# Cross-attention block with layer norms and block-quantised FP6 feed-forward layer

A Trainium2 kernel in raw Bass, and a series of changes to it. Each change is traced through the code, then its result is given.

Set-up splits the projection weights into scaled F16 high and low parts, quantises the FFN weights block by block to FP6 values, transposes them through PSUM and parks the results in DRAM. For each batch, token chunks are normalised, transposed and projected to keys, queries and values; eight attention units then run over 2048 context rows, with row maxima, exponentials on the scalar engine and row sums added partly by accumulating DMAs. A tail loop over `TT` = 8 token tiles applies the output projection, residual, second norm, FP6 quantisation and the FFN product. Many buffers are reused: `SUMS[4]` is the storage of `WD`, and `X1`, `XD` and `XDT` lie in `R` and `V`. Every engine runs its own stream, and explicit semaphores with cumulative counts order all hand-overs.

## The inputs

The reference program's inputs, by name, type and shape:

~~~text
x: float32 [8, 1024, 512]
ctx_1024: float32 [8, 2048, 512]
mask_BxS2_bf1: bool [8, 2048]
L0_xattn_Wq: float32 [512, 512]
L0_xattn_Wk: float32 [512, 512]
L0_xattn_Wv: float32 [512, 512]
L0_xattn_Wo: float32 [512, 512]
L0_xattn_bo: float32 [512]
L0_xattn_g1: float32 [512]
L0_xattn_b1: float32 [512]
L0_xattn_g2: float32 [512]
L0_xattn_b2: float32 [512]
L0_ffn_weight: float32 [512, 512]
L0_ffn_bias: float32 [512]
~~~

## The kernel

This version passes the check below. Parts that the changes do not touch are left out, as marked.

~~~python
from contextlib import ExitStack
import concourse.bass as bass
from concourse import mybir
F32, F16, F8, U8 = mybir.dt.float32, mybir.dt.float16, mybir.dt.float8e4, mybir.dt.uint8
ALU, ACT, AX = mybir.AluOpType, mybir.ActivationFunctionType, mybir.AxisListType
P = 128
def ds(start, n):
    return slice(start, start + n)
HALF = 512
EPS = 1e-5
MASK_K = MASK_Q = 60000.0
MAX_SCALE = 256.0
W_SCALE = 64.0
BLOCK = 32
FP6_MAX, SCALE_MIN = 7.5, 1e-30
FP8_STEP = 64.0
def apart(eng, mark):
    eng.sem_inc(mark, 1)
class Chain:
    def __init__(self, eng, sem, mark):
        self.eng, self.sem, self.mark, self.n = eng, sem, mark, 0
    def did(self, ins):
        ins.then_inc(self.sem, 1)
        self.n += 1
    def settle(self):
        self.eng.wait_ge(self.sem, self.n)
    def settle_apart(self):
        self.settle()
        apart(self.eng, self.mark)
def build(nc, x, ctx_in, mask, wqT, wkT, wvT, woT, bo, affine_in, w, wb, out):
    B, T, D = x.shape
    C = ctx_in.shape[1]
    H, HD = 16, D // 16
    CC = D // P
    G = H * HD // P
    J = P // HD
    assert (T, C, D, CC, G, J) == (1024, 2048, 512, 4, 4, 4)
    KT = C // P
    NU = 2 * G
    QT = HALF // P
    XCH, CCH = T // HALF, C // HALF
    NCH = XCH + CCH
    qk = lambda f: [("qk", f, i) for i in range(4)]
    vs = lambda f: [("v", f, i) for i in range(4)]
    FRONT = [p for f in range(NCH) for p in qk(f) + (vs(f) if XCH <= f < NCH - 2 else [])] + vs(NCH - 2) + vs(NCH - 1)
    PARTS = ((0, HD + 2, 2 * HD + 2), (2 * HD, 0, HD))
    MASK = (HD, 3 * HD)
    def piece(r, h):
        o, i = divmod(r, 4)
        return o // 2, 2 * (o % 2) + i // 2, 2 * h + i % 2
    HEAD = [(r, 0) for r in range(16)] + [(r, 1) for r in range(8, 16)]
    NHEAD = len(HEAD)
    DURING = dict(zip(FRONT[-16:], [3, 3, 3, 3] + [3, 3, 3, 3] + [0, 3, 3, 3] + [4, 4, 4, 3]))
    TURN_AFTER = FRONT[-2]
    CALLS_FIRST = XCH
    NEXT_AT = (2, T // P - 1)
    CALLS = CCH + T // P + len(NEXT_AT)
    def call_x1(b, i):
        return b * CALLS + CALLS_FIRST + CCH + i + 1 + (sum(a < i for a in NEXT_AT) if b + 1 < B else 0)
    call_next = lambda b, i: call_x1(b, i) + 1
    TURN_AT = 1
    NB = D // BLOCK
    RESIDUAL = ((0, 1), (1, 1), (2, 2), (4, 4))
    SCALE = float(HD) ** -0.5
    TT = T // P
    split_dram = nc.dram_tensor("weights_split", [P, 3 * CC * D], F32, kind="Internal").ap()
    wd_dram = nc.dram_tensor("ffn_weights_quantised", [P, CC * D], F32, kind="Internal").ap()
    wo_dram = nc.dram_tensor("out_weights_split", [P, CC * D], F32, kind="Internal").ap()
    levels = nc.dram_tensor("levels", [2, HALF], F16, kind="Internal").ap()
    mask_dram = nc.dram_tensor("mask_rows", [B, C], F16, kind="Internal").ap()
    nc.disable_value_cache = True
    with ExitStack() as es:
        sb = lambda name, shape, dt: es.enter_context(nc.sbuf_tensor(name, shape, dt))
        sem = lambda name: es.enter_context(nc.semaphore(name))
        KA = sb("keys_stacked", [P, H * C], F16)
        QA = sb("queries_stacked", [P, NU * J * HALF], F16)
        V = sb("values", [P, KT * D], F32)
        WO, WD = (sb(f"w{n}T", [P, CC, D], F32) for n in "od")
        W3 = sb("wkT_wvT_wqT", [P, 3 * CC * D], F32)
        split = lambda t: t.bitcast(F16).rearrange("p (s c d) -> p s c d", s=2, c=CC)
        WK, WV, WQ = (split(W3[:, CC * D * i:CC * D * i + CC * D]) for i in range(3))
        R = sb("region", [P, 8192], F32)
        T4 = [split(R[:, 2048 * i:2048 * i + 2048]) for i in range(2)]
        XB = [t.rearrange("p (n d) -> p n d", n=4) for t in (R[:, 4096:6144], V[:, 12 * D:16 * D], V[:, 8 * D:12 * D])]
        chunk_tokens = lambda c: XB[(0, 1, 2, 0, 1, 0)[c]]
        PR = [R[:, 2048 * i:2048 * i + 2048] for i in range(4)]
        SUMS = [W3[:, J * HALF * i:J * HALF * (i + 1)] for i in range(3)] + \
            [sb("sums3", [P, J * HALF], F32)[:, :]] + [w_[:, :, :].rearrange("p c d -> p (c d)") for w_ in (WD, WO)]
        KS = [t.bitcast(F16).rearrange("p (s g t) -> p s g t", s=2, g=G) for t in (R[:, 6144:8192], SUMS[3])]
        AO = QA[:, :].bitcast(F32)
        AO_UNIT = J * HALF // 2
        ao_part = lambda n, part: QA[:, ds(n * 2 * AO_UNIT + AO_UNIT + part * HALF, HALF)]
        WOS = WO[:, :, :].rearrange("p c d -> p (c d)")
        WOP = split(WOS)
        WO_FIRST = split(AO[:, 2 * AO_UNIT:4 * AO_UNIT])
        X1 = R[:, 0:4096].rearrange("p (i d) -> p i d", i=TT)
        XD = [V[:, D * i:D * i + D] for i in range(2)]
        XDT = [V[:, D * (2 + i):D * (3 + i)].bitcast(F16).rearrange("p (s c t) -> p s c t", s=2, c=CC) for i in range(2)]
        WDP = split(WD[:, :, :].rearrange("p c d -> p (c d)"))
        RL = sb("row_sums_inverse", [P, HALF], F32)
        TF = [RL[:, :], sb("tokens_full", [P, HALF], F32)[:, :]]
        TF_FIRST = [V[:, D * i:D * i + D] for i in (6, 7)]
        Y8 = [RL[:, P * i:P * i + P].bitcast(F8) for i in range(2)]
        bo_all, wb_all = V[:, 4 * D:5 * D], V[:, 5 * D:6 * D]
        ident = sb("ident", [P, P], F32)
        ones = sb("ones", [P, HD], F32)
        zeros = sb("zeros", [HD, P], F16)
        spare = sb("spare", [P, 4], F32)
# ... lines 109 to 124 left out
        PS = es.enter_context(nc.psum_tensor("banks", [P, 8, HALF], F32))
        MXB = [PS[:, 0:2, :], PS[:, 2:4, :]]
        bank = lambda c: PS[:, c, :]
        OB, LB = bank(6), bank(7)
        PJB = [OB, LB]
        LEAD = 4
        out_bank = lambda i: bank((0, 1, 6, 7)[i % LEAD])
        turn_bank = lambda n: PS[0:J * QT, 7 if n == NU - 1 else 4, 0:P]
        def wide(n, tile):
            return n == NU - 1 or n == NU - 2 and tile >= 9
# ... lines 135 to 147 left out
        def buffers(n):
            return [(0, 1, 2, 3, 4), (3, 1, 0, 2, 4), (2, 1, 3, 0, 4)][n % 3]
# ... lines 150 to 204 left out
        s_op = sem("out_projected")
        s_x1 = sem("x1_made")
        s_nz = sem("x1_normalised")
        s_fb = sem("x1_biased")
        s_qd = sem("quantised_small")
        s_xd = sem("quantised")
        s_rn = sem("x1_rstd_made")
        s_tt = sem("quantised_transposed")
        s_tc = sem("quantised_copied")
        s_tr = sem("quantised_low_part")
        s_ff = sem("ffn_done")
        s_y = sem("y_made")
        s_out = [sem(f"out_stored{i}") for i in range(2)]
        s_dve = sem("vector_chain")
        s_aparts = [sem(f"mark{i}") for i in range(3)]
        blk = es.enter_context(nc.Block())
        @blk.sync
        def _(e):
            x_chunks = lambda b: x[ds(b, 1)].rearrange("a (c n p) d -> p (a c) n d", p=P, n=4)
            def tokens(c, src):
                e.dma_start(chunk_tokens(c), src).then_inc(s_x[c % 3], 16)
            for i, src in enumerate((wkT, wvT, wqT)):
                e.dma_start(W3[:, CC * D * i:CC * D * i + CC * D].rearrange("p (c d) -> p c d", c=CC),
                            src.rearrange("(c p) n -> p c n", p=P)).then_inc(s_wf, 16)
            e.dma_start(XB[0], w.rearrange("(n p) c -> p n c", p=P)).then_inc(s_w, 16)
            e.dma_start(R[0:B, 0:C // 4].bitcast(U8), mask).then_inc(s_w, 16)
            e.dma_start(affine[:, :, :], affine_in).then_inc(s_w, 16)
            tokens(1, x_chunks(0)[:, 1])
            e.dma_start(WO[:, :, :], woT.rearrange("(c p) n -> p c n", p=P)).then_inc(s_wof, 16)
            e.wait_ge(s_wl, 3)
            e.dma_start(split_dram, V[:, 0:3 * CC * D]).then_inc(s_wd, 16)
            e.wait_ge(s_tt, 4)
            tokens(0, x_chunks(0)[:, 0])
            e.wait_ge(s_tr, 4)
            e.dma_start(wd_dram, SUMS[4]).then_inc(s_fs, 16)
            e.wait_ge(s_msk, 2)
            e.dma_start(mask_dram, R[0:B, 1024:1024 + C // 2].bitcast(F16)).then_inc(s_mdr, 16)
            e.wait_ge(s_cst, 2)
            e.dma_start(levels.rearrange("(a r) c -> a r c", a=1),
                        QA[0:1, 0:2 * HALF].rearrange("a (r c) -> a r c", r=2)).then_inc(s_mdr, 16)
            e.wait_ge(s_mdr, 32)
            for par in range(2):
                for a in range(H // 2):
# ... lines 248 to 251 left out
            def projection_weights():
                e.dma_start(W3[:, :], split_dram).then_inc(s_wr, 16)
# ... lines 254 to 259 left out
            for b in range(0, B):
                xb = x_chunks(b)
                def context_tokens(c, turned):
                    e.wait_ge(s_tp, b * (CC * NCH) + CC * (turned + 1))
                    tokens(c, context_chunks(b)[:, c - XCH])
# ... lines 265 to 307 left out
                for row, src in ((bo_all, bo), (wb_all, wb)):
                    e.dma_start(row, src.rearrange("(a n) -> a n", a=1).broadcast_to([P, D])).then_inc(s_xl[0], 16)
                e.wait_ge(s_pv, b * (NU * KT) + (NU - 1) * KT + 14 + 4)
                e.wait_ge(s_pr, 14 * (b * NU + NU) + 2)
                for h, (first, n) in enumerate(RESIDUAL):
                    e.dma_start(X1[:, ds(first, n), :], xb[:, first // 4, ds(first % 4, n), :]).then_inc(s_xl[h], 16)
                e.dma_start(SUMS[4], wd_dram).then_inc(s_fl, 16)
                e.wait_ge(s_pv, b * (NU * KT) + NU * KT + 4)
# ... lines 316 to 330 left out
        def _(e):
# ... lines 332 to 350 left out
            def rstd(count, var=ve, out=rs):
                e.wait_ge(s_ve, count)
                e.tensor_tensor(out[:, :], var[:, :], mhalf[:, 0:var.shape[1]], ALU.pow).then_inc(s_rs, 1)
# ... lines 354 to 356 left out
            for b in range(0, B):
# ... lines 358 to 378 left out
                for g in range(0, G):
                    for q in range(2):
                        n = b * NU + 2 * g + q
                        def pair(p, dst, halfway=None):
                            i = 2 * (p % 2)
                            for h in range(2):
                                half = ds(2 * HALF * h, 2 * HALF)
                                e.wait_ge(s_ex, n * (KT * J) + (2 * p + 1) * J + 2 * h + 4)
                                e.tensor_tensor(SUMS[dst][:, half], PR[i][:, half], PR[i + 1][:, half],
                                                ALU.add).then_inc(s_pr, 1)
                                if h == 0 and halfway:
                                    halfway()
# ... lines 391 to 393 left out
                        def merge(i, p, src):
                            e.wait_ge(s_pr, n * 14 + 2 + 2 * (p + 1))
                            if i > 0:
                                e.wait_ge(s_acc, (3 * n + i) * 16)
                            e.dma_start(SUMS[first], SUMS[src], accum_op=ALU.add).then_inc(s_acc, 16)
                        def merge_late(p, src):
                            e.wait_ge(s_pr, n * 14 + 2 + 2 * (p + 1))
                            e.dma_start(SUMS[second], SUMS[src], accum_op=ALU.add).then_inc(s_ac2, 16)
                        def merge_last():
                            e.wait_ge(s_ac2, (late - 1) * 16)
                            src = buffers(2 * g + q - 1)[2]
                            e.wait_ge(s_pr, n * 14 + 2)
                            e.dma_start(SUMS[second], SUMS[src], accum_op=ALU.add).then_inc(s_ac2, 16)
                        if end:
                            merge_last()
# ... lines 409 to 418 left out
                        def normalise():
                            e.wait_ge(s_inv, n - 1)
                            ao = AO[:, ds((2 * g + q - 2) * AO_UNIT, HALF)]
                            e.tensor_tensor(ao, ao, RL[:, :], ALU.mult).then_inc(s_an, 1)
                        e.wait_ge(s_pv, n * KT + 4 + (3 if g + q == 0 else 4))
                        pair(2, two, normalise if 2 * g + q >= 2 else None)
# ... lines 425 to 429 left out
                        if g + q == 0:
                            e.wait_ge(s_fs, 16)
                            if b > 0:
                                e.wait_ge(s_ff, b * TT)
                        pair(4, second)
                        e.wait_ge(s_acc, (3 * n + 1) * 16)
# ... lines 436 to 439 left out
                        if 2 * g + q < NU - 2:
                            if g + q > 0:
                                e.wait_ge(s_pv, n * KT + 4 + 5)
                            elif b > 0:
                                e.wait_ge(s_op, b * TT)
                            for h in range(2):
                                half = ds(2 * HALF * h, 2 * HALF)
                                e.wait_ge(s_ex, n * (KT * J) + 15 * J + 2 * h + 4)
                                e.tensor_tensor(SUMS[5][:, half], PR[2][:, half], PR[3][:, half],
                                                ALU.add).then_inc(s_pt, 1)
                def out_bias(i):
                    for h, (first, n) in enumerate(RESIDUAL):
                        if i == first:
                            e.wait_ge(s_xl[h], b * 48 + 48 if h == 0 else b * 16 + 16)
                    e.tensor_tensor(X1[:, i, :], X1[:, i, :], bo_all, ALU.add).then_inc(s_xb, 1)
                def x1_rstd(i):
                    var, out, shift = ve1[i % 2], rs1[i % 2], nb1[i % 2]
                    e.wait_ge(s_ve, call_x1(b, i))
                    if i >= 2:
                        e.wait_ge(s_nz, b * TT + i - 1)
                    e.tensor_tensor(out[:, :], var[:, :], mhalf[:, 0:1], ALU.pow).then_inc(s_rn, 1)
                    e.wait_ge(s_rn, b * TT + i + 1)
                    e.tensor_scalar(shift[:, :], mv1[i % 2][:, 0:1], out[:, :], -1.0,
                                    ALU.mult, ALU.mult).then_inc(s_rs, 1)
                def full_size(i):
                    e.wait_ge(s_qd, b * TT + i + 1)
                    e.tensor_tensor(XD[i % 2].rearrange("p (k e) -> p k e", e=BLOCK),
                                    Y8[i % 2].rearrange("p (k e) -> p k e", e=BLOCK),
                                    scale64[i % 2][:, :].rearrange("p (k o) -> p k o", o=1)
                                    .broadcast_to([P, NB, BLOCK]), ALU.mult).then_inc(s_xd, 1)
                out_bias(0)
                out_bias(1)
                for i in range(TT + 1):
                    if i < TT:
                        x1_rstd(i)
                    if i > 0:
                        full_size(i - 1)
                        e.tensor_tensor(X1[:, i - 1, :], X1[:, i - 1, :], wb_all, ALU.add).then_inc(s_fb, 1)
                    if i + 2 < TT:
                        out_bias(i + 2)
                    if i == NEXT_AT[0] and b + 1 < B:
                        next_rstd(0)
                if b + 1 < B:
                    low_tokens(b + 1, 0, TF_FIRST, halfway=lambda: next_rstd(1))
        @blk.vector
        def _(e):
            ch = Chain(e, s_dve, s_aparts[2])
            sums_turned = TF[1].rearrange("p (k e) -> p k e", e=HD)
            def norm_stats(tiles, stats, mean_var, var, twice=False):
# ... lines 489 to 496 left out
                if twice:
                    e.tensor_scalar(var, mean_var[:, :, 1], 1 + EPS, EPS * EPS, ALU.mult, ALU.add).then_inc(s_ve, 1)
                else:
                    e.tensor_scalar(var, mean_var[:, :, 1], EPS, None, ALU.add).then_inc(s_ve, 1)
            def centre(dst, src, mean, rstd):
                return e.tensor_scalar(dst, src, mean, rstd, ALU.subtract, ALU.mult)
            def token_stats(c, b, call):
                e.wait_ge(s_x[c % 3], b * (NCH // 3 * 16) + c // 3 * 16 + 16)
                if c >= XCH:
                    e.wait_ge(s_rs, call - 1)
                yield from norm_stats([chunk_tokens(c)[:, i, :] for i in range(4)], stats, mv, ve[:, :], c < XCH)
            def norm(c, b, call):
                tiles = [chunk_tokens(c)[:, i, :] for i in range(4)]
                twice = c < XCH
                yield from token_stats(c, b, call)
                yield
                e.wait_ge(s_rs, call)
                for i in range(4):
                    ins = centre(tiles[i], tiles[i], mv[:, i, 0:1], rs[:, i:i + 1])
                    if i == 1:
                        yield
                ins.then_inc(s_nx, 1)
            def fp6_small(t, y8, scale):
                tb = t.rearrange("p (k e) -> p k e", e=BLOCK)
                yb = y8.rearrange("p (k e) -> p k e", e=BLOCK)
# ... lines 522 to 532 left out
            def fp6(t):
                ch.did(fp6_small(t, Y8[0], scale64[0]))
                ch.settle_apart()
                tb, yb = (v.rearrange("p (k e) -> p k e", e=BLOCK) for v in (t, Y8[0]))
                return e.tensor_tensor(tb, yb, scale64[0][:, :].rearrange("p (k o) -> p k o", o=1)
                                       .broadcast_to([P, NB, BLOCK]), ALU.mult)
            e.wait_ge(s_wf, 48)
            for i in range(3):
                e.wait_ge(s_wh, i + 1)
                vi = split(V[:, CC * D * i:CC * D * (i + 1)])
                e.scalar_tensor_tensor(vi[:, 1, :, :].rearrange("p c d -> p (c d)"), W3[:, CC * D * i:CC * D * (i + 1)],
                                       W_SCALE, vi[:, 0, :, :].rearrange("p c d -> p (c d)"),
                                       ALU.mult, ALU.subtract).then_inc(s_wl, 1)
            e.wait_ge(s_w, 16 * 3)
            for n in range(4):
                fp6(XB[0][:, n, :]).then_inc(s_xd, 1)
            e.wait_ge(s_wof, 16)
            e.wait_ge(s_woh, 1)
            e.scalar_tensor_tensor(WO_FIRST[:, 1, :, :].rearrange("p c d -> p (c d)"), WOS, W_SCALE,
                                   WO_FIRST[:, 0, :, :].rearrange("p c d -> p (c d)"),
                                   ALU.mult, ALU.subtract).then_inc(s_wol, 1)
            for n in range(4):
                e.wait_ge(s_tc, n + 1)
                e.scalar_tensor_tensor(WDP[:, 1, :, n * P:n * P + P], PS[:, n, :].rearrange("p (c t) -> p c t", c=CC),
                                       W_SCALE, WDP[:, 0, :, n * P:n * P + P], ALU.mult, ALU.subtract).then_inc(s_tr, 1)
            def queries_tokens(b, calls):
                yield from norm(0, b, calls[0])
                yield
                yield from norm(1, b, calls[1])
            for _ in queries_tokens(0, (1, 2)):
                pass
            for b in range(B):
                def low_part(f, i):
                    j = FRONT.index(("qk", f, i))
                    e.wait_ge(s_k1, b * (NCH * G) + G * f + i + 1)
                    e.scalar_tensor_tensor(KS[f % 2][:, 1, i, :], PJB[j % 2], 1.0 / W_SCALE, KS[f % 2][:, 0, i, :],
                                           ALU.mult, ALU.subtract).then_inc(s_k2, 1)
                NH = 2 * J * QT * NU
                def reduce_half(idx, parity, buf, r, h):
                    e.wait_ge(s_mxf, b * NH + idx + 1)
                    a, t, c = piece(r, h)
                    e.tensor_reduce(mpart[:, buf, :, a, t, c], MXB[parity], AX.X, ALU.max).then_inc(s_mxd, 1)
                def max_row(idx, buf, r):
                    for h in range(2):
                        reduce_half(idx + h, h, buf, r, h)
                def maxima(buf, n, reduced):
                    e.wait_ge(s_mxd, b * NH + reduced + 2)
                    e.tensor_reduce(nmax[:, buf, :], mpart[:, buf].rearrange("p j a t c -> p (j a t) c"), AX.X, ALU.max, negate=True).then_inc(s_nm, 1)
                def unit(g, q, last):
# ... lines 582 to 584 left out
                    def invert_first(m):
                        e.wait_ge(s_on, m + 2)
                        ch.did(e.transpose(TF[1], RL[:, :]))
                        ch.settle()
                        ch.did(e.reciprocal(sums_turned[:, :, 0], sums_turned[:, :, 0]))
                    def invert_rest():
                        ch.settle()
                        e.transpose(RL[:, :].rearrange("p (k e) -> p k e", e=HD),
                                    sums_turned[:, :, 0:1].broadcast_to([P, HALF // HD, HD])).then_inc(s_inv, 1)
                    def normalise(m, n):
                        e.wait_ge(s_inv, m + 1)
                        ao = AO[:, ds(n * AO_UNIT, HALF)]
                        e.tensor_tensor(ao, ao, RL[:, :], ALU.mult).then_inc(s_an, 1)
                    def last_sums(m):
                        first, one, two, three, second = buffers(n)
                        late = b * (2 * NU - 2) + 2 * n
                        def made(t, h):
                            e.wait_ge(s_ex, m * (KT * J) + t * J + 2 * h + 4)
                        def pair(p, dst):
                            i = 2 * (p % 2)
                            for h in range(2):
                                half = ds(2 * HALF * h, 2 * HALF)
                                made(2 * p + 1, h)
                                e.tensor_tensor(SUMS[dst][:, half], PR[i][:, half], PR[i + 1][:, half],
                                                ALU.add).then_inc(s_pr, 1)
                        def add(t, last_of_pair):
                            for h in range(2):
                                half = ds(2 * HALF * h, 2 * HALF)
# ... lines 613 to 619 left out
                        def parts(u):
                            e.wait_ge(s_an, b * NU + u + 2)
                            ao = AO[:, ds(u * AO_UNIT, HALF)]
                            ch.did(e.tensor_copy(ao_part(u, 0), ao))
                            ch.settle()
                            e.tensor_tensor(ao_part(u, 1), ao, ao_part(u, 0), ALU.subtract).then_inc(s_al, 1)
                        e.wait_ge(s_pr, m * 14 + 2)
                        normalise(m - 2, n - 2)
# ... lines 628 to 699 left out
                def x1_sum(i):
                    e.wait_ge(s_op, b * TT + i + 1)
                    e.wait_ge(s_xb, b * TT + i + 1)
                    e.scalar_tensor_tensor(X1[:, i, :], out_bank(i), 1.0 / W_SCALE, X1[:, i, :],
                                           ALU.mult, ALU.add).then_inc(s_x1, 1)
                def x1_stats(i):
                    e.wait_ge(s_x1, b * TT + i + 1)
                    ch.did(e.bn_stats(stats1[:, 0, :], X1[:, i, :]))
                def x1_variance(i):
                    if i >= 2:
                        e.wait_ge(s_rs, call_x1(b, i - 2))
                        e.wait_ge(s_nz, b * TT + i - 1)
                    ch.settle()
                    ch.did(e.bn_aggr(mv1[i % 2][:, :], stats1[:, 0, :]))
                    ch.settle()
                    e.tensor_scalar(ve1[i % 2][:, :], mv1[i % 2][:, 1:2], EPS, None, ALU.add).then_inc(s_ve, 1)
                blocks = lambda t: t.rearrange("p (k e) -> p k e", e=BLOCK)
                def block_maxima(i):
                    e.wait_ge(s_nz, b * TT + i + 1)
                    ch.did(e.tensor_reduce(amax[:, :], blocks(XD[i % 2]), AX.X, ALU.max, apply_absolute_value=True))
                def block_scales(i):
                    if i >= 2:
                        e.wait_ge(s_xd, 4 + b * TT + i - 1)
                    ch.settle()
                    ch.did(e.tensor_scalar(scale64[i % 2][:, :], amax[:, :], FP8_STEP / FP6_MAX, FP8_STEP * SCALE_MIN,
                                           ALU.mult, ALU.max))
                def block_inverses(i):
                    ch.settle()
                    ch.did(e.reciprocal(inv64[:, :], scale64[i % 2][:, :]))
                def quantise(i):
                    ch.settle()
                    e.tensor_tensor(blocks(Y8[i % 2]), blocks(XD[i % 2]),
                                    inv64[:, :].rearrange("p (k o) -> p k o", o=1).broadcast_to([P, NB, BLOCK]),
                                    ALU.mult, saturate=False).then_inc(s_qd, 1)
                def y_tile(i):
                    e.wait_ge(s_ff, b * TT + i + 1)
                    e.wait_ge(s_fb, b * TT + i + 1)
                    e.scalar_tensor_tensor(X1[:, i, :], bank(4 + i % 2), 1.0 / W_SCALE, X1[:, i, :],
                                           ALU.mult, ALU.add).then_inc(s_y, 1)
                def turned_low(k):
                    e.wait_ge(s_tc, 4 + b * TT + k + 1)
                    e.tensor_tensor(XDT[k % 2][:, 1], bank(2 + k % 2).rearrange("p (c t) -> p c t", c=CC),
                                    XDT[k % 2][:, 0], ALU.subtract).then_inc(s_tr, 1)
                def last_part():
                    m = b * NU + NU - 1
                    e.wait_ge(s_an, m + 2)
                    e.wait_ge(s_lh, b + 1)
                    e.tensor_tensor(ao_part(NU - 1, 1), AO[:, ds((NU - 1) * AO_UNIT, HALF)], ao_part(NU - 1, 0),
                                    ALU.subtract).then_inc(s_ll, 1)
                for i in range(TT + 3):
                    new, old = i < TT, 1 <= i <= TT
                    if new:
# ... lines 752 to 756 left out
                    if old:
                        block_scales(i - 1)
                    if new:
                        x1_variance(i)
                    if old:
                        block_inverses(i - 1)
                        quantise(i - 1)
                    if i == 0:
                        last_part()
                    if 2 <= i <= TT + 1:
                        turned_low(i - 2)
                    if i == TT + 1:
                        for _ in parts[1]:
                            pass
                    if i >= 3:
                        y_tile(i - 3)
                    if 1 <= i <= NEXT_AT[0]:
                        next(parts[0], None)
        @blk.scalar
        def _(e):
            e.wait_ge(s_wf, 48)
            for i in range(3):
                vi = split(V[:, CC * D * i:CC * D * (i + 1)])
                e.activation(vi[:, 0, :, :].rearrange("p c d -> p (c d)"), W3[:, CC * D * i:CC * D * (i + 1)],
                             ACT.Copy, scale=W_SCALE).then_inc(s_wh, 1)
            for n in range(4):
                e.wait_ge(s_tt, n + 1)
                e.activation(WDP[:, 0, :, n * P:n * P + P], PS[:, n, :].rearrange("p (c t) -> p c t", c=CC),
                             ACT.Copy, scale=W_SCALE).then_inc(s_tc, 1)
            e.wait_ge(s_wof, 16)
            e.wait_ge(s_cst, 2)
            e.activation(WO_FIRST[:, 0, :, :].rearrange("p c d -> p (c d)"), WOS, ACT.Copy,
                         scale=W_SCALE).then_inc(s_woh, 1)
            e.wait_ge(s_mdr, 32)
            for b in range(0, B):
                def turned(b, c, buf, x_side, ccs=range(CC), full=TF, first_bank=4):
                    for cc in ccs:
                        k = CC * c + cc
                        e.wait_ge(s_tp, b * (CC * NCH) + k + 1)
                        if k >= 2:
                            e.wait_ge(s_tl, b * (CC * NCH) + k - 1)
                        for dst, done in ((full[cc % 2], s_tf), (T4[buf][:, 0, cc, :], s_te)):
                            e.activation(dst, bank(first_bank + cc % 2), ACT.Identity,
                                         bias=affine[:, 2 * x_side + 1, cc:cc + 1],
                                         scale=affine[:, 2 * x_side, cc:cc + 1]).then_inc(done, 1)
                def centred(c, first, n):
                    e.wait_ge(s_rs, call_next(b, NEXT_AT[c]))
                    for i in range(first, first + n):
                        ins = e.activation(chunk_tokens(c)[:, i, :], chunk_tokens(c)[:, i, :], ACT.Identity,
                                           bias=nb[:, i:i + 1], scale=rs[:, i:i + 1])
                    if first + n == 4:
                        ins.then_inc(s_nx, 1)
                def high_part(f, i, j):
                    if f > 1 and i % 2 == 0:
                        e.wait_ge(s_kd[f % 2][i // 2], (b * NCH // 2 + f // 2) * (16 * 3 * J))
                    e.wait_ge(s_pj, b * len(FRONT) + j + 1)
                    e.activation(KS[f % 2][:, 0, i, :], PJB[j % 2], ACT.Copy, scale=1.0 / W_SCALE).then_inc(s_k1, 1)
                def value(f, i, j):
                    e.wait_ge(s_pj, b * len(FRONT) + j + 1)
                    e.activation(V[:, ds((4 * (f - XCH) + i) * D, D)], PJB[j % 2], ACT.Copy,
                                 scale=1.0 / W_SCALE).then_inc(s_vv, 1)
                def exps(m, k, u, halfway=None):
                    kt = 4 * k + u
                    n = m % NU
                    e.wait_ge(s_pv, m * KT + kt + (2 if kt in (2, 3) and n in (0, NU - 1) else 1))
                    for j in range(J):
# ... lines 823 to 829 left out
                        e.activation(PR[u % 4][:, j * HALF:j * HALF + HALF], score_bank(m % NU, kt, j)[0], ACT.Exp,
                                     scale=SCALE).then_inc(s_ex, 1)
                        if j == 1 and halfway:
                            halfway()
                def turned_maxima(n, buf):
                    e.wait_ge(s_mt, b * NU + n + 1)
                    e.activation(mT[buf][:, :], turn_bank(n), ACT.Copy, scale=1.0 / MAX_SCALE).then_inc(s_mc, 1)
                def unit(g, q, last):
                    n = 2 * g + q
# ... lines 839 to 841 left out
                    def row_sums(m, steps):
                        e.wait_ge(s_an, m + 1)
                        e.wait_ge(s_pv, m * KT + 4 + steps)
                        e.activation(RL[:, :], LB, ACT.Copy).then_inc(s_on, 1)
                    def turned():
                        e.wait_ge(s_mr, 64 * (m + 1))
                        turned_maxima(n + 1, 1 - q)
# ... lines 849 to 861 left out
                    def outputs():
                        if n < NU - 2:
                            e.wait_ge(s_pv, m * KT + KT + 4)
                        else:
                            e.wait_ge(s_po, 2 * b + n - (NU - 2) + 1)
                        e.activation(AO[:, ds(n * AO_UNIT, HALF)], OB, ACT.Copy).then_inc(s_oc, 1)
                    if not end:
                        exps(m + 1, 0, 0, outputs)
                    else:
                        outputs()
                        row_sums(m, KT)
                        e.wait_ge(s_an, m + 2)
                        e.activation(ao_part(n, 0), AO[:, ds(n * AO_UNIT, HALF)], ACT.Copy).then_inc(s_lh, 1)
                if b == 0:
                    turned(0, 0, 0, 1, range(CC), TF_FIRST, 6)
# ... lines 877 to 890 left out
                    unit(g, 1, False)
                unit(G - 1, 0, True)
                unit(G - 1, 1, True)
                for i in range(TT + 2):
                    if i >= 2:
                        k = i - 2
                        e.wait_ge(s_tt, 4 + b * TT + k + 1)
                        if k >= 2:
                            e.wait_ge(s_ff, b * TT + k - 1)
                        e.activation(XDT[k % 2][:, 0], bank(2 + k % 2).rearrange("p (c t) -> p c t", c=CC),
                                     ACT.Copy).then_inc(s_tc, 1)
                    if i < TT:
                        e.wait_ge(s_rs, call_x1(b, i))
                        e.activation(XD[i % 2], X1[:, i, :], ACT.Identity, bias=nb1[i % 2][:, :],
                                     scale=rs1[i % 2][:, :]).then_inc(s_nz, 1)
                    if i in (4, 5) and b + 1 < B:
                        centred(0, (i - 4) * 2, 2)
                    if i == TT:
                        e.wait_ge(s_out[0], b * 64 + 64)
# ... lines 910 to 914 left out
        @blk.tensor
        def _(e):
            def turn(dst, src):
                for i in range(4):
                    mm = e.transpose(dst[:, i * P:i * P + P], src(i), ident[:, :])
                return mm
            e.wait_ge(s_id, 2)
            for n in range(4):
                e.wait_ge(s_xd, n + 1)
                turn(bank(n), lambda c: XB[0][:, n, c * P:c * P + P]).then_inc(s_tt, 1)
            e.wait_ge(s_tr, 4)
            e.wait_ge(s_w, 16 * 3)
            for b in range(0, B):
                def turn_chunk(b, c, first_bank=4):
                    e.wait_ge(s_nx, b * NCH + c + 1)
                    if c == 1 and b > 0:
                        e.wait_ge(s_y, b * TT)
                    for cc in range(CC):
                        k = CC * c + cc
                        if k >= 2:
                            e.wait_ge(s_te, b * (CC * NCH) + k - 1)
                        turn(bank(first_bank + cc % 2), lambda i: chunk_tokens(c)[:, i, cc * P:cc * P + P]).then_inc(s_tp, 1)
                        yield
                def contract(bank, lhs, rhs):
                    for cc in range(CC):
                        mm = e.matmul(bank, lhs(cc), rhs(cc), start=(cc == 0), stop=(cc == CC - 1))
                    return mm
                def contract_split(bank, lhs, rhs, beside, turning):
                    for cc in range(CC):
                        for i, (p, r) in enumerate(((0, 0), (0, 1), (1, 0))):
                            mm = e.matmul(bank, lhs(p, cc), rhs(r, cc), start=(cc == 0 and i == 0),
                                          stop=(cc == CC - 1 and i == 2))
                        next(beside, None)
                        if cc % 2 == 0:
                            next(turning, None)
                    return mm
                def front():
# ... lines 952 to 955 left out
                    done = 0
                    def head(first, n):
                        for d in range(first, first + n):
                            if d in (0, NHEAD):
# ... lines 960 to 968 left out
                    for j, (p, f, i) in enumerate(FRONT):
# ... lines 970 to 983 left out
                        if p == "qk":
                            W = WK if f >= XCH else WQ
                            contract_split(PJB[j % 2], lambda s, cc: W[:, s, cc, i * P:i * P + P],
                                           lambda s, cc: tok[:, s, cc, :], beside, turning).then_inc(s_pj, 1)
                        else:
                            contract_split(PJB[j % 2], lambda s, cc: tok[:, s, cc, i * P:i * P + P],
                                           lambda s, cc: WV[:, s, cc, :], beside, turning).then_inc(s_pj, 1)
                        if (p, f, i) == TURN_AFTER:
                            turn_maxima(b * NU, 0)
                NH = 2 * J * QT * NU
                STR = 3 * HD + 2
# ... lines 995 to 1004 left out
                def stream(dst, lhs, rhs, i):
                    return e.add_instruction(mybir.InstMatmult(
                        name=nc.get_next_instruction_name(), engine=mybir.EngineType.PE,
                        ins=[e.lower_ap(rhs), e.lower_ap(lhs, for_matmul_weights=True)], outs=[e.lower_ap(dst)],
                        start_tensor_calc=True, stop_tensor_calc=True, tile_size=(2 * HD, P),
                        tile_position=(2 * HD * i, 0), ldweights=False))
                def turn_maxima(m, buf):
                    e.wait_ge(s_nm, m + 1)
                    e.matmul(turn_bank(m % NU), nmax[:, buf, :], ident[:, :], start=True, stop=True).then_inc(s_mt, 1)
# ... lines 1014 to 1038 left out
                    def max_part(h):
                        e.wait_ge(s_mxd, count + (h + 1))
                        max_pair(h, *piece_of, h, loaded=h == 1)
                    def outputs():
                        e.wait_ge(s_ex, ex + (u * J + J + 2))
                        for j in range(J):
                            mm = e.matmul(OB[HD * j:HD * j + HD, :], V[:, ds(v + u * D + HD * j, HD)],
                                          PR[u][:, j * HALF:j * HALF + HALF], start=False, stop=end,
                                          skip_group_check=True)
                        return mm
# ... lines 1049 to 1077 left out
                def clear(bank, left, count):
                    e.wait_ge(left, count)
                    e.matmul(bank[:, 0:2], zeros[:, :], zeros[:, 0:2], start=True, stop=False,
                             skip_group_check=True)
# ... lines 1082 to 1088 left out
                    def at(k, head, to, tq, made):
                        ex = (m * (KT * J) + k * (4 * J))
                        ka = g * (J * C) + k * (4 * P)
                        if not made:
                            return ex, ka, k * (4 * D) + g * P, [None] * QT
                        count = (b * NH + (2 * g + q) * (2 * J * QT) + k * 8 + 2 * NHEAD)
                        return ex, ka, k * (4 * D) + g * P, [(count + 2 * t, to, tq, 4 * head + t) for t in range(QT)]
                    def turn_next(ex):
                        if last:
                            e.wait_ge(s_on, m + 1)
                        else:
                            e.wait_ge(s_ex, ex + (2 * J + 2))
                        turn_maxima(m + 1, 1 - q)
# ... lines 1102 to 1150 left out
                def out_project(i):
                    if i == 0:
                        e.wait_ge(s_wo, b * 16 + 16)
                    if i == 0:
                        e.wait_ge(s_al, (b + 1) * (NU - 1))
                    if i == 4:
                        e.wait_ge(s_ll, b + 1)
                    if i == 2:
                        e.wait_ge(s_oc, b * NU + NU + 1)
                    if i == 3:
                        e.wait_ge(s_on, b * NU + NU + 1)
                    if i >= LEAD:
                        e.wait_ge(s_x1, b * TT + i - LEAD + 1)
                    contract_split(out_bank(i), lambda s, cc: ao_part(2 * cc + i // 4, s)[:, ds(i % 4 * P, P)],
                                   lambda s, cc: WOP[:, s, cc, :], iter(()), iter(())).then_inc(s_op, 1)
                def turn_quantised(k):
                    e.wait_ge(s_xd, 4 + b * TT + k + 1)
                    if k >= 2:
                        e.wait_ge(s_tr, 4 + b * TT + k - 1)
                    turn(bank(2 + k % 2), lambda c: XD[k % 2][:, c * P:c * P + P]).then_inc(s_tt, 1)
                def ffn(k):
                    e.wait_ge(s_tr, 4 + b * TT + k + 1)
                    if k >= 2:
                        e.wait_ge(s_y, b * TT + k - 1)
                    if k == 0:
                        e.wait_ge(s_fl, b * 16 + 16)
                    contract_split(bank(4 + k % 2), lambda s, cc: XDT[k % 2][:, s, cc, :],
                                   lambda s, cc: WDP[:, s, cc, :], iter(()), iter(())).then_inc(s_ff, 1)
                first_turns = turn_chunk(b + 1, 0, 6) if b + 1 < B else iter(())
                for i in range(LEAD):
                    out_project(i)
                for k in range(TT):
                    if k < LEAD:
                        turn_quantised(k)
                        out_project(k + LEAD)
                    if k == TT - 2:
                        e.wait_ge(s_x1, b * TT + TT)
# ... lines 1188 to 1196 left out
                if b + 1 == B:
                    e.wait_ge(s_y, b * TT + TT)
def kernel(x, ctx_1024, mask_BxS2_bf1, L0_xattn_Wq, L0_xattn_Wk, L0_xattn_Wv, L0_xattn_Wo, L0_xattn_bo,
           L0_xattn_g1, L0_xattn_b1, L0_xattn_g2, L0_xattn_b2, L0_ffn_weight, L0_ffn_bias):
# ... lines 1201 to 1213 left out
    aps = [nc.dram_tensor(f"in_{k}", a.shape, mybir.dt.from_np(a.dtype), kind="ExternalInput").ap()
           for k, a in ins.items()]
    y = nc.dram_tensor("out", ins["x"].shape, F32, kind="ExternalOutput").ap()
# ... lines 1217 to 1220 left out
~~~

## The check

Each version is built for the chip and then run in the instruction-level simulator with its race detector on. The run must end, and the outputs must be finite and agree with the reference within bounds. A version can fail by a data race (a PSUM bank conflict among them), a semaphore race, a deadlock, NaN or inf, wrong values, a read of memory that it has not written, or a refusal by the build. The simulator fills memory that was never written with NaN and refuses most reads of bytes that still belong to an earlier tile.

## Change 1, to the kernel above

~~~diff
--- before.py
+++ after.py
@@ -95,8 +95,7 @@
         WO_FIRST = split(AO[:, 2 * AO_UNIT:4 * AO_UNIT])
         X1 = R[:, 0:4096].rearrange("p (i d) -> p i d", i=TT)
         XD = [V[:, D * i:D * i + D] for i in range(2)]
-        XDT = [V[:, D * (2 + i):D * (3 + i)].bitcast(F16).rearrange("p (s c t) -> p s c t", s=2, c=CC) for i in range(2)]
-        WDP = split(WD[:, :, :].rearrange("p c d -> p (c d)"))
+        XDT = [V[:, D * (2 + i):D * (3 + i)].rearrange("p (c t) -> p c t", c=CC) for i in range(2)]
         RL = sb("row_sums_inverse", [P, HALF], F32)
         TF = [RL[:, :], sb("tokens_full", [P, HALF], F32)[:, :]]
         TF_FIRST = [V[:, D * i:D * i + D] for i in (6, 7)]
@@ -211,7 +210,6 @@
         s_rn = sem("x1_rstd_made")
         s_tt = sem("quantised_transposed")
         s_tc = sem("quantised_copied")
-        s_tr = sem("quantised_low_part")
         s_ff = sem("ffn_done")
         s_y = sem("y_made")
         s_out = [sem(f"out_stored{i}") for i in range(2)]
@@ -235,7 +233,7 @@
             e.dma_start(split_dram, V[:, 0:3 * CC * D]).then_inc(s_wd, 16)
             e.wait_ge(s_tt, 4)
             tokens(0, x_chunks(0)[:, 0])
-            e.wait_ge(s_tr, 4)
+            e.wait_ge(s_tc, 4)
             e.dma_start(wd_dram, SUMS[4]).then_inc(s_fs, 16)
             e.wait_ge(s_msk, 2)
             e.dma_start(mask_dram, R[0:B, 1024:1024 + C // 2].bitcast(F16)).then_inc(s_mdr, 16)
@@ -551,10 +549,6 @@
             e.scalar_tensor_tensor(WO_FIRST[:, 1, :, :].rearrange("p c d -> p (c d)"), WOS, W_SCALE,
                                    WO_FIRST[:, 0, :, :].rearrange("p c d -> p (c d)"),
                                    ALU.mult, ALU.subtract).then_inc(s_wol, 1)
-            for n in range(4):
-                e.wait_ge(s_tc, n + 1)
-                e.scalar_tensor_tensor(WDP[:, 1, :, n * P:n * P + P], PS[:, n, :].rearrange("p (c t) -> p c t", c=CC),
-                                       W_SCALE, WDP[:, 0, :, n * P:n * P + P], ALU.mult, ALU.subtract).then_inc(s_tr, 1)
             def queries_tokens(b, calls):
                 yield from norm(0, b, calls[0])
                 yield
@@ -734,12 +728,7 @@
                 def y_tile(i):
                     e.wait_ge(s_ff, b * TT + i + 1)
                     e.wait_ge(s_fb, b * TT + i + 1)
-                    e.scalar_tensor_tensor(X1[:, i, :], bank(4 + i % 2), 1.0 / W_SCALE, X1[:, i, :],
-                                           ALU.mult, ALU.add).then_inc(s_y, 1)
-                def turned_low(k):
-                    e.wait_ge(s_tc, 4 + b * TT + k + 1)
-                    e.tensor_tensor(XDT[k % 2][:, 1], bank(2 + k % 2).rearrange("p (c t) -> p c t", c=CC),
-                                    XDT[k % 2][:, 0], ALU.subtract).then_inc(s_tr, 1)
+                    e.tensor_tensor(X1[:, i, :], bank(4 + i % 2), X1[:, i, :], ALU.add).then_inc(s_y, 1)
                 def last_part():
                     m = b * NU + NU - 1
                     e.wait_ge(s_an, m + 2)
@@ -763,8 +752,6 @@
                         quantise(i - 1)
                     if i == 0:
                         last_part()
-                    if 2 <= i <= TT + 1:
-                        turned_low(i - 2)
                     if i == TT + 1:
                         for _ in parts[1]:
                             pass
@@ -781,8 +768,8 @@
                              ACT.Copy, scale=W_SCALE).then_inc(s_wh, 1)
             for n in range(4):
                 e.wait_ge(s_tt, n + 1)
-                e.activation(WDP[:, 0, :, n * P:n * P + P], PS[:, n, :].rearrange("p (c t) -> p c t", c=CC),
-                             ACT.Copy, scale=W_SCALE).then_inc(s_tc, 1)
+                e.activation(WD[:, :, n * P:n * P + P], PS[:, n % 2, :].rearrange("p (c t) -> p c t", c=CC),
+                             ACT.Copy).then_inc(s_tc, 1)
             e.wait_ge(s_wof, 16)
             e.wait_ge(s_cst, 2)
             e.activation(WO_FIRST[:, 0, :, :].rearrange("p c d -> p (c d)"), WOS, ACT.Copy,
@@ -897,7 +884,7 @@
                         e.wait_ge(s_tt, 4 + b * TT + k + 1)
                         if k >= 2:
                             e.wait_ge(s_ff, b * TT + k - 1)
-                        e.activation(XDT[k % 2][:, 0], bank(2 + k % 2).rearrange("p (c t) -> p c t", c=CC),
+                        e.activation(XDT[k % 2], bank(2 + k % 2).rearrange("p (c t) -> p c t", c=CC),
                                      ACT.Copy).then_inc(s_tc, 1)
                     if i < TT:
                         e.wait_ge(s_rs, call_x1(b, i))
@@ -921,8 +908,10 @@
             e.wait_ge(s_id, 2)
             for n in range(4):
                 e.wait_ge(s_xd, n + 1)
-                turn(bank(n), lambda c: XB[0][:, n, c * P:c * P + P]).then_inc(s_tt, 1)
-            e.wait_ge(s_tr, 4)
+                if n >= 2:
+                    e.wait_ge(s_tc, n - 1)
+                turn(bank(n % 2), lambda c: XB[0][:, n, c * P:c * P + P]).then_inc(s_tt, 1)
+            e.wait_ge(s_tc, 4)
             e.wait_ge(s_w, 16 * 3)
             for b in range(0, B):
                 def turn_chunk(b, c, first_bank=4):
@@ -1166,16 +1155,16 @@
                 def turn_quantised(k):
                     e.wait_ge(s_xd, 4 + b * TT + k + 1)
                     if k >= 2:
-                        e.wait_ge(s_tr, 4 + b * TT + k - 1)
+                        e.wait_ge(s_tc, 4 + b * TT + k - 1)
                     turn(bank(2 + k % 2), lambda c: XD[k % 2][:, c * P:c * P + P]).then_inc(s_tt, 1)
                 def ffn(k):
-                    e.wait_ge(s_tr, 4 + b * TT + k + 1)
+                    e.wait_ge(s_tc, 4 + b * TT + k + 1)
                     if k >= 2:
                         e.wait_ge(s_y, b * TT + k - 1)
                     if k == 0:
                         e.wait_ge(s_fl, b * 16 + 16)
-                    contract_split(bank(4 + k % 2), lambda s, cc: XDT[k % 2][:, s, cc, :],
-                                   lambda s, cc: WDP[:, s, cc, :], iter(()), iter(())).then_inc(s_ff, 1)
+                    contract(bank(4 + k % 2), lambda cc: XDT[k % 2][:, cc, :],
+                             lambda cc: WD[:, cc, :]).then_inc(s_ff, 1)
                 first_turns = turn_chunk(b + 1, 0, 6) if b + 1 < B else iter(())
                 for i in range(LEAD):
                     out_project(i)
~~~

The FFN weights and quantised tokens, kept so far as F16 high and low parts (the weights scaled), become plain F32 tiles multiplied by `contract`, with `s_tc` replacing `s_tr` and set-up transposes alternating between two banks. Two things are to be checked: whether each `s_tc` wait covers the last read of the bank that `turn` rewrites, and whether no factor `W_SCALE` remains between `WD`, `XDT` and `y_tile`.

`turn(bank(n % 2), ...)` writes banks 0, 1, 0, 1, and the scalar loop reads `PS[:, n % 2, :]` in the same sequence after `e.wait_ge(s_tt, n + 1)`. With the vector subtraction gone, that activation is the reader. Turn 2 waits for `s_tc` at 1 and turn 3 for 2, the completions of copies 0 and 1, which read banks 0 and 1. In the batches `s_tc` starts from 4, so `4 + b * TT + k - 1` is reached when copy k - 2 has left `bank(2 + k % 2)`. Each bank is read out before its rewrite. `s_tc` at 4 also puts all four column blocks of `WD` ahead of the store to `wd_dram`.

The `WD` and `XDT` copies are both `ACT.Copy` without `scale`. `contract` sums four 128-row products into `bank(4 + k % 2)`, and `y_tile` adds that bank to `X1` without `1.0 / W_SCALE`. The factor is absent at both ends. `XDT[k % 2]` is rewritten after `s_ff` at `b * TT + k - 1`, when `ffn(k - 2)` has finished.

Verdict: it passes the check.

Result: the version passed the check.

## Change 2, on top of change 1

~~~diff
--- before.py
+++ after.py
@@ -445,10 +445,10 @@
                                 e.wait_ge(s_ex, n * (KT * J) + 15 * J + 2 * h + 4)
                                 e.tensor_tensor(SUMS[5][:, half], PR[2][:, half], PR[3][:, half],
                                                 ALU.add).then_inc(s_pt, 1)
+                e.wait_ge(s_xl[0], b * 48 + 48)
                 def out_bias(i):
-                    for h, (first, n) in enumerate(RESIDUAL):
-                        if i == first:
-                            e.wait_ge(s_xl[h], b * 48 + 48 if h == 0 else b * 16 + 16)
+                    if i == 4:
+                        e.wait_ge(s_xl[1], b * 16 + 16)
                     e.tensor_tensor(X1[:, i, :], X1[:, i, :], bo_all, ALU.add).then_inc(s_xb, 1)
                 def x1_rstd(i):
                     var, out, shift = ve1[i % 2], rs1[i % 2], nb1[i % 2]
@@ -468,6 +468,8 @@
                 out_bias(0)
                 out_bias(1)
                 for i in range(TT + 1):
+                    if i > 0:
+                        full_size(i - 1)
                     if i < TT:
                         x1_rstd(i)
                     if i > 0:
~~~

The waits for the residual loads are regrouped into one on `s_xl[0]` ahead of `out_bias` and one on `s_xl[1]` at tile 4, and a `full_size(i - 1)` call is added before `x1_rstd`. Two things are to be checked: whether each `X1` tile has landed before `out_bias` reads it, and whether `s_xd` rises by the count per tile that its waiters assume.

`RESIDUAL` makes four loads: h = 0 brings tile 0, h = 1 tile 1, h = 2 tiles 2 and 3, h = 3 tiles 4 to 7. Each adds 16 to its own `s_xl[h]`. `s_xl[0]` also gets 16 each from `bo_all` and `wb_all`, so `b * 48 + 48` covers those rows and tile 0. Inside `out_bias` the one wait left is on `s_xl[1]` at tile 4. `out_bias(1)`, called before the loop, therefore reads and rewrites `X1[:, 1, :]` with nothing waited for on `s_xl[1]`. `s_xl[0]` proves nothing about the second load. Its write and this read are a data race.

`full_size(i - 1)` now runs twice per trip from `i = 1` on, and each call adds 1 to `s_xd`: 16 per batch against the 8 that `4 + b * TT + k + 1` assumes. `turn_quantised(1)` is thus released by the second call for tile 0. That fault begins at `i = 1`, behind `out_bias(1)` in the same stream, so the unguarded load is met first.

Verdict: it fails with a data race.

Result: the version failed with a data race.

~~~text
RaceCondition: Single-core race (core 0)
READ(region) without proper synchronization with prior op WRITE(region) that updates residual_loaded1 to 16, but this READ only waited on residual_loaded1 >= 0. The prior op is SDMA packets on HWDGE queue of SP (qSPDynamicHW) engines 0,1,2,3,4,5,6,7,8,9,10,11,12,13,14,15 (#219 on engine 0).
Prior Instruction I-307 :  SP DMACopy out=[dt.float32@region_set+512:[[8192, 128], [1, 512]]] in=[dt.float32@in_x_set+65536:[[512, 128], [1, 512]]] queue=qSPDynamicHW mode=Copy oob_is_err=True cce_op=AluOpType.bypass single_packet=False ant_dge_precooked=True  update:S[residual_loaded1]+=16
[cut]
~~~

## Change 3, to the kernel above

~~~diff
--- before.py
+++ after.py
@@ -235,7 +235,7 @@
             e.dma_start(split_dram, V[:, 0:3 * CC * D]).then_inc(s_wd, 16)
             e.wait_ge(s_tt, 4)
             tokens(0, x_chunks(0)[:, 0])
-            e.wait_ge(s_tr, 4)
+            e.wait_ge(s_tc, 4)
             e.dma_start(wd_dram, SUMS[4]).then_inc(s_fs, 16)
             e.wait_ge(s_msk, 2)
             e.dma_start(mask_dram, R[0:B, 1024:1024 + C // 2].bitcast(F16)).then_inc(s_mdr, 16)
~~~

Before storing `SUMS[4]` to `wd_dram`, the sync engine now waits for `s_tc` to reach 4 instead of `s_tr`. Two things are to be checked: whether both parts of `WDP` are completely written when that store reads `SUMS[4]`, and whether the `s_fs` wait still keeps the first `pair(4, second)` from writing `SUMS[4]` while any set-up access to `WD` is outstanding.

`SUMS[4]` is the whole of `WD`, so the store to `wd_dram` reads both F16 parts of `WDP`. The scalar engine writes `WDP[:, 0, ...]` and raises `s_tc`; the vector engine writes `WDP[:, 1, ...]` after `e.wait_ge(s_tc, n + 1)` and raises `s_tr`. Before its loop the vector engine stands at `e.wait_ge(s_woh, 1)`, and the scalar engine raises `s_woh` only after all four copies. When `s_tc` reaches 4, then, not one low part has been written. The sync engine may issue the store at that count, while the vector engine passes `s_woh` and starts its subtraction for n = 0 into the same bytes. The store waits for no `s_tr`, and the vector engine's set-up loop waits for no `s_fs`. The store's read and the vector write of `WD` are unordered, which is a data race; the stored low half can also predate the subtraction.

`s_fs` at 16 still says that the store has read `SUMS[4]` before `pair(4, second)` writes it, but no longer implies the four subtractions. The tensor engine's `e.wait_ge(s_tr, 4)` stands unchanged; the conflict arises earlier, in set-up.

Verdict: it fails with a data race.

Result: the version failed with a data race.

~~~text
RaceCondition: Single-core race (core 0)
WRITE(wdT) without proper synchronization with prior op READ(wdT) that updates None to 16, but this WRITE only waited on None >= 0. The prior op is SDMA packets on HWDGE queue of SP (qSPDynamicHW) engines 0,1,2,3,4,5,6,7,8,9,10,11,12,13,14,15 (#10 on engine 0).
Prior Instruction I-65 :  SP DMACopy wait:S[quantised_copied]>=4 out=[dt.float32@ffn_weights_quantised_set:[[2048, 128], [1, 2048]]] in=[dt.float32@wdT_set:[[2048, 128], [1, 2048]]] queue=qSPDynamicHW mode=Copy oob_is_err=True cce_op=AluOpType.bypass single_packet=False ant_dge_precooked=True  update:S[ffn_weights_stored]+=16
[cut]
~~~
